# Start-up rework: order of the GpSimd constants, epsilon folded into the ScalarE square root, Newton step on VectorE, and filler matmuls to keep TensorE warm

A Trainium2 kernel in raw Bass, reviewed for correctness before it was run.

## The reference

~~~python
import numpy as np
import jax
import jax.numpy as jnp
def _softmax(x, axis=-1):
    return jax.nn.softmax(x, axis=axis)
def _gelu(x):
    return jax.nn.gelu(x, approximate=True)
def _silu(x):
    return jax.nn.silu(x)
def _sigmoid(x):
    return jax.nn.sigmoid(x)
def _layernorm(x, axis=-1, eps=1e-05):
    m = jnp.mean(x, axis=axis, keepdims=True)
    v = jnp.var(x, axis=axis, keepdims=True)
    return (x - m) / jnp.sqrt(v + eps)
def _scatter_add(tgt, idx, src, axis=0):
    return tgt.at[idx].add(src)
def _segment_sum(src, seg, n):
    return jax.ops.segment_sum(src, seg, n)
kernel_name = 'mk_recurrent_d1_jaxref_r8_f07194'
def setup_inputs(seed: int=0):
    np.random.seed(seed)
    _w = jnp.asarray
    def _L0_attn_setup():
        import jax, jax.numpy as jnp
        import numpy as np
        key = jax.random.key(seed)
        ks = jax.random.split(key, 5)
        B, S, D = (1, 512, 256)
        H, Dh = (16, 128)
        scale = 1.0 / np.sqrt(D).astype(np.float32)
        return {'x': jax.random.normal(ks[0], (B, S, D), dtype=jnp.float32), 'W_K': jax.random.normal(ks[1], (H, Dh, D), dtype=jnp.float32) * scale, 'W_Q': jax.random.normal(ks[2], (H, Dh, D), dtype=jnp.float32) * scale, 'W_V': jax.random.normal(ks[3], (H, Dh, D), dtype=jnp.float32) * scale, 'W_O': jax.random.normal(ks[4], (D, H * Dh), dtype=jnp.float32) * scale}
    _L0_attn_in = _L0_attn_setup()
    def _L0_ffn_setup():
        import jax, jax.numpy as jnp
        import numpy as np
        B_, S, D = (4, 512, 256)
        OUT = 256
        E, R = (8, 16)
        ALPHA = 32.0
        SCALING = ALPHA / R
        key = jax.random.key(seed)
        ks = jax.random.split(key, 6)
        x = jax.random.normal(ks[0], (B_, S, D), dtype=jnp.float32)
        W_base = jax.random.normal(ks[1], (OUT, D), dtype=jnp.float32) * D ** (-0.5)
        b_base = jax.random.normal(ks[2], (OUT,), dtype=jnp.float32) * 0.01
        router_W = jax.random.normal(ks[3], (E, D), dtype=jnp.float32) * D ** (-0.5)
        A = jax.random.normal(ks[4], (E, R, D), dtype=jnp.float32) * D ** (-0.5)
        Bw = jax.random.normal(ks[5], (E, OUT, R), dtype=jnp.float32) * 0.02
        return {'x': x, 'W_base': W_base, 'b_base': b_base, 'router_W': router_W, 'A': A, 'Bw': Bw}
    _L0_ffn_in = _L0_ffn_setup()
    _d = {'L0_attn_x': _L0_attn_in['x'], 'L0_attn_W_K': _L0_attn_in['W_K'], 'L0_attn_W_Q': _L0_attn_in['W_Q'], 'L0_attn_W_V': _L0_attn_in['W_V'], 'L0_attn_W_O': _L0_attn_in['W_O'], 'L0_ffn_W_base': _L0_ffn_in['W_base'], 'L0_ffn_b_base': _L0_ffn_in['b_base'], 'L0_ffn_router_W': _L0_ffn_in['router_W'], 'L0_ffn_A': _L0_ffn_in['A'], 'L0_ffn_Bw': _L0_ffn_in['Bw']}
    _x0 = _d['L0_attn_x']
    _d['L0_attn_x'] = jax.random.normal(jax.random.fold_in(jax.random.key(seed), 1), (1, 2048, 256), dtype=_x0.dtype)
    del _x0
    return _d
def reference(L0_attn_x, L0_attn_W_K, L0_attn_W_Q, L0_attn_W_V, L0_attn_W_O, L0_ffn_W_base, L0_ffn_b_base, L0_ffn_router_W, L0_ffn_A, L0_ffn_Bw):
    def _L0_attn_ref(x, W_K, W_Q, W_V, W_O):
        import jax, jax.numpy as jnp
        import numpy as np
        b, pos, d_model = x.shape
        d_head = W_K.shape[1]
        k = jnp.einsum('ihd,bpd->biph', W_K, x)
        q = jnp.einsum('ihd,bpd->biph', W_Q, x)
        v = jnp.einsum('ihd,bpd->biph', W_V, x)
        scores = jnp.einsum('biph,biqh->biqp', k, q)
        mask = jnp.tril(jnp.ones((pos, pos), dtype=x.dtype))
        masked = scores * mask - jnp.float32(10000000000.0) * (1.0 - mask)
        attn = jax.nn.softmax(masked / jnp.sqrt(jnp.float32(d_head)), axis=-1)
        z = jnp.einsum('biqp,biph->biqh', attn, v)
        z_flat = jnp.transpose(z, (0, 2, 1, 3)).reshape(b, pos, -1)
        out = jnp.einsum('df,bqf->bqd', W_O, z_flat)
        return out
    def _L0_ffn_ref(x, W_base, b_base, router_W, A, Bw):
        import jax, jax.numpy as jnp
        import numpy as np
        B_, S, D = (4, 512, 256)
        OUT = 256
        E, R = (8, 16)
        ALPHA = 32.0
        SCALING = ALPHA / R
        base_out = jnp.einsum('bsd,od->bso', x, W_base) + b_base
        logits = jnp.einsum('bsd,ed->bse', jax.lax.stop_gradient(x), router_W)
        routing_probs = jax.nn.softmax(logits, axis=-1)
        expert_idx = jnp.argmax(routing_probs, axis=-1)
        onehot = jax.nn.one_hot(expert_idx, E, dtype=x.dtype)
        h = jnp.einsum('bsd,erd->bser', x, A)
        h = h * onehot[..., None]
        delta = jnp.einsum('bser,eor->bso', h, Bw)
        return base_out + delta * SCALING
    x = L0_attn_x
    xn = _layernorm(x, axis=-1)
    s = _L0_attn_ref(xn, L0_attn_W_K, L0_attn_W_Q, L0_attn_W_V, L0_attn_W_O)
    g = _silu(_L0_ffn_ref(xn, L0_ffn_W_base, L0_ffn_b_base, L0_ffn_router_W, L0_ffn_A, L0_ffn_Bw))
    x = x + s * g
    return x
_drawn_inputs = setup_inputs
def setup_inputs(seed=0):
    import zlib
    import numpy as np
    out = dict(_drawn_inputs(seed))
    spreads = {}
    factors = {'L0_ffn_b_base': 25.325}
    for name, (base, spread) in spreads.items():
        noise = np.random.default_rng([zlib.crc32(name.encode()), seed]).standard_normal(out[name].shape)
        drawn = base * np.exp(spread * noise) if base else spread * noise
        out[name] = jnp.asarray(drawn.astype(out[name].dtype))
    for name, factor in factors.items():
        out[name] = (out[name] * factor).astype(out[name].dtype)
    return out
~~~

## The kernel before

This version passed the check below.

Parts that the change does not touch are left out, as marked.

~~~python
from collections import namedtuple
from contextlib import ExitStack
import concourse.bass as bass
from concourse import mybir
ALU = mybir.AluOpType
ACT = mybir.ActivationFunctionType
AX = mybir.AxisListType.X
F32 = mybir.dt.float32
F32R = mybir.dt.float32r
BF16 = mybir.dt.bfloat16
P = 128
TB = 4
BW = TB * P
LAG = 3
PROBS = LAG + 1
SCORE_BANKS = 3
SEED_AHEAD = 2
ORDER_LAG = 6
AUX_BANKS = 3
X_FIRST = 56
LORA_STEP = 49
MASKED = -1.0e10
SCALING = 2.0
EPS = 1e-5
Score = namedtuple("Score", "n head g kt")
Value = namedtuple("Value", "n head g kt")
RowMax = namedtuple("RowMax", "aux head g q c last")
Project = namedtuple("Project", "aux ev which head b")
ProjectV = namedtuple("ProjectV", "aux ev pair b half")
SplitZ = namedtuple("SplitZ", "gi")
Sums = namedtuple("Sums", "aux gi")
Out = namedtuple("Out", "aux gi half")
Normed = namedtuple("Normed", "aux ev c b")
Moments = namedtuple("Moments", "b")
Scale = namedtuple("Scale", "b")
Route = namedtuple("Route", "aux b half")
# ... lines 37 to 66 left out
SCHEDULE = (
# ... lines 68 to 78 left out
START = (
# ... lines 80 to 82 left out
FIRST = (
# ... lines 84 to 94 left out
LAST = (
# ... lines 96 to 139 left out
def attention_layer(nc, x, wqk, wv, wo, ffn_w, lora_b, bias, out):
    S, D = x.shape[1], x.shape[2]
    DC = D // P
    NT, NB = S // P, S // BW
    H = wqk.shape[1]
    PAIRS = H // 2
    E = 8
    R = lora_b.shape[0] // E
    FW = D + E + E * R
    SCALE = float(P) ** -0.5
    assert DC == 2 and NT == TB * NB and H % 2 == 0 and E * R == P
    plan, _, _ = plan_program(PAIRS, NB)
    TILES = 2 * TB * NB * (NB + 1) // 2
    GROUPS = 2 * NB
    with ExitStack() as ctx:
        def sb(name, shape, dt=F32):
            return ctx.enter_context(nc.sbuf_tensor(name, shape, dt))
        def sem(name):
            return ctx.enter_context(nc.semaphore(name))
        xT_hi, xT_lo = (sb(f"xT_{s}", [P, DC, S], F32R) for s in ("hi", "lo"))
        kT_hi, kT_lo = (sb(f"kT_{s}", [P, 6, BW], F32R) for s in ("hi", "lo"))
        qT_hi, qT_lo = (sb(f"qT_{s}", [P, NB, BW], F32R) for s in ("hi", "lo"))
# ... lines 162 to 173 left out
        wraw = sb("wraw", [P, 3, BW])
        wqk_hi, wqk_lo = (sb(f"wqk_{s}", [P, 2, 2, DC, P], F32R) for s in ("hi", "lo"))
        wv_hi, wv_lo = (sb(f"wv_{s}", [P, DC, 2 * P], F32R) for s in ("hi", "lo"))
        wo_hi, wo_lo = (sb(f"wo_{s}", [P, 2, D], F32R) for s in ("hi", "lo"))
        ident = sb("ident", [P, P])
        ident_bf = sb("ident_bf", [P, P], BF16)
        mask_bf = sb("mask_bf", [P, P], BF16)
        mask_rows = sb("mask_rows", [P, BW])
        zeros = sb("zeros", [P, P])
        wait_slot = sb("wait_slot", [P, AUX_BANKS])
        ones = sb("ones", [P, P])
        ones_r = sb("ones_r", [P, P], F32R)
        stats = sb("stats", [P, NT, 6])
        moments = sb("moments", [P, NT, 2])
        rstd = sb("rstd", [P, 6, NT])
        rank = sb("rank", [P, TB, E])
        warm = sb("warm", [P, 2])
        route = sb("route", [P, 6, TB, E])
        routed = sb("routed", [P, TB, E * R])
        rT_hi, rT_lo = (sb(f"rT_{s}", [P, TB, P], F32R) for s in ("hi", "lo"))
        gates = sb("gates", [P, 2, TB, D])
        ps = ctx.enter_context(nc.psum_tensor("ps", [P, 8, BW], F32))
        st = [ps[:, k, :] for k in range(SCORE_BANKS)]
        zb = [ps[:, SCORE_BANKS + k, :] for k in range(2)]
        aux = [ps[:, SCORE_BANKS + 2 + k, :] for k in range(AUX_BANKS)]
        max_dram = nc.dram_tensor("max_dram", (H * NB, BW), F32, kind="Internal").ap()
        x_in = [sem(f"x_in{b}") for b in range(NB)]
        wqk_in, wv_in, wo_in = sem("wqk_in"), sem("wv_in"), sem("wo_in")
        weight_hi = sem("weight_hi")
        wqk_ready, wv_ready, wo_ready = sem("wqk_ready"), sem("wv_ready"), sem("wo_ready")
        consts = sem("consts")
        made = sem("made")
        stats_done = sem("stats_done")
        moments_done = sem("moments_done")
        sqrt_done = sem("sqrt_done")
        normed = sem("normed")
        scaled = sem("scaled")
        aux_full = sem("aux_full")
        aux_hi = sem("aux_hi")
        aux_free = sem("aux_free")
        max_ready = sem("max_ready")
        max_out = sem("max_out")
        max_spread = [sem(f"max_spread{k}") for k in range(2)]
        max_ordered = sem("max_ordered")
        bits_set = sem("bits_set")
        seeded = sem("seeded")
        scores_ready = sem("scores_ready")
        probs_ready = sem("probs_ready")
        hi_ready = sem("hi_ready")
# ... lines 223 to 235 left out
        def k_slot(head, b):
            return NB + b if head % 2 and b < 2 else b
        scores = [job for job in plan if isinstance(job, Score)]
        first_tile = {job.head * NB + job.g: job.n for job in scores if job.kt == 0}
        gate_aux = {job.b: job.aux for job in plan if isinstance(job, Gate)}
        silus = [job.b for job in plan if isinstance(job, Silu)]
        out_aux = {(job.gi - GROUPS * PAIRS + NB, job.half): job.aux for job in plan if isinstance(job, Out)}
        max_blocks = [job.head * NB + job.g for job in plan if isinstance(job, RowMax) and job.last]
        order_at, tile = [], 0
        for job in plan:
# ... lines 246 to 251 left out
        def tiles_until(gi):
            return gi // GROUPS * TILES + sum(TB * (k % NB + 1) for k in range(gi % GROUPS + 1))
        def mm3(dst, w_hi, w_lo, m_hi, m_lo, first=True, last=True, seed=False):
            nc.tensor.matmul(dst, w_hi, m_hi, start=first, stop=False, skip_group_check=seed)
            nc.tensor.matmul(dst, w_hi, m_lo, start=False, stop=False, skip_group_check=seed)
# ... lines 257 to 283 left out
        def _(sp):
# ... lines 285 to 295 left out
            def ffn_weights():
# ... lines 297 to 301 left out
                sp.dma_start(wraw[:, 2, 0:D], lora_b).then_inc(ffn_in, 16)
                sp.dma_start(wraw[:, 2, D:2 * D], bias.partition_broadcast(P)).then_inc(ffn_in, 16)
            out_t = out[0].rearrange("(b t p) d -> b p t d", p=P, t=TB)
            blocks = 0
            for job in plan:
# ... lines 307 to 324 left out
                if at == 0:
                    weights(0, wqk, 2 * i + 1, wqk_ready, 2 * i + 1, wqk_in)
                if at == 1 and not last:
                    weights(1, wv, i + 1, wv_ready, i + 1, wv_in)
                if at == 10 and not last:
                    weights(2, wo, i + 1, wo_ready, i + 1, wo_in)
                if at == 12 and not last:
                    weights(0, wqk, 2 * i + 2, wqk_ready, 2 * i + 2, wqk_in)
                if at == 12 and last:
                    ffn_weights()
                if at == X_FIRST and last:
                    sp.wait_ge(seeded, tiles_until(GROUPS * PAIRS - 3))
                    sp.dma_start(x_copy(0), xt[0]).then_inc(x_again[0], 16)
                if at == TILES - 1 and last:
                    sp.wait_ge(seeded, PAIRS * TILES)
                    sp.dma_start(x_copy(2), xt[2]).then_inc(x_again[2], 16)
                    sp.wait_ge(lo_ready, PAIRS * TILES)
                    sp.wait_ge(sum_done, PAIRS * TILES)
                    for b in (1, 3):
                        sp.dma_start(x_copy(b), xt[b]).then_inc(x_again[b], 16)
            sp.wait_ge(stored, 2 * 16 * NB)
        @block.gpsimd
        def _(pool):
            def split_weights(raw, hi, lo, arrived, count, nth, ready):
                pool.wait_ge(arrived, count)
                nc.gpsimd.tensor_tensor(hi, raw, zeros[:, 0:1].broadcast_to([P, raw.shape[-1]]), ALU.add)\
                  .then_inc(weight_hi, 1)
                pool.wait_ge(weight_hi, nth)
                nc.gpsimd.tensor_tensor(lo, raw, f32(hi), ALU.subtract).then_inc(ready, 1)
            def flat(t):
                return t.rearrange("p a b -> p (a b)") if len(t.shape) == 3 else t.rearrange("p a b c -> p (a b c)")
            nc.gpsimd.memset(ident[:, :], 0.0).then_inc(made, 1)
            nc.gpsimd.memset(ident_bf[:, :], 0.0).then_inc(made, 1)
            nc.gpsimd.memset(mask_bf[:, :], 0.0).then_inc(made, 1)
            nc.gpsimd.memset(mask_rows[:, :], 0.0).then_inc(made, 1)
            nc.gpsimd.memset(zeros[:, :], 0.0)
            nc.gpsimd.memset(ones[:, :], 1.0).then_inc(made, 1)
            for e in range(E):
                nc.gpsimd.memset(rank[:, :, e:e + 1], float(E - e))
            pool.wait_ge(made, 5)
            diagonal = dict(compare_op=ALU.not_equal, base=0, pattern=[[-1, P]], channel_multiplier=1)
            nc.gpsimd.affine_select(out=ident[:, :], in_=ident[:, :], fill=1.0, **diagonal)
            nc.gpsimd.affine_select(out=ident_bf[:, :], in_=ident_bf[:, :], fill=1.0, **diagonal)
            nc.gpsimd.affine_select(out=mask_bf[:, :], in_=mask_bf[:, :], compare_op=ALU.is_ge, fill=MASKED,
                                    base=0, pattern=[[1, P]], channel_multiplier=-1)
            nc.gpsimd.affine_select(out=mask_rows[:, BW - P:], in_=mask_rows[:, BW - P:], compare_op=ALU.is_ge,
                                    fill=MASKED, base=0, pattern=[[-1, P]], channel_multiplier=1)
            nc.gpsimd.tensor_copy(ones_r[:, :], ones[:, :]).then_inc(consts, 1)
            split_weights(wraw[:, 0, :], flat(wqk_hi[:, 0]), flat(wqk_lo[:, 0]), wqk_in, 16, 1, wqk_ready)
            split_weights(wraw[:, 1, :], flat(wv_hi[:, :, :]), flat(wv_lo[:, :, :]), wv_in, 16, 2, wv_ready)
            his, finals = 2, 0
            for job in plan:
                if isinstance(job, Scale) and job.b:
                    pool.wait_ge(normed, TB + 4 * (job.b + 1))
                    for t in range(TB * job.b, TB * (job.b + 1)):
                        nc.gpsimd.tensor_scalar(acc[:, t, :], acc[:, t, :], moments[:, t, 0:1], rstd[:, 5, t:t + 1],
                                                ALU.subtract, ALU.mult).then_inc(scaled, 1)
                if isinstance(job, Final) and job.b < 2:
                    t, mine = TB * job.b + 2 * job.half, slice(2 * job.half, 2 * job.half + 2)
                    finals += 1
                    pool.wait_ge(gated, silus.index(job.b) + 1)
                    pool.wait_ge(aux_free, out_aux[job.b, job.half] + 1)
                    a = acc[:, t:t + 2, :]
                    nc.gpsimd.tensor_tensor(a, a, gated_rows(job.b)[:, mine, :], ALU.mult).then_inc(attended, 1)
                    pool.wait_ge(attended, finals)
                    pool.wait_ge(x_again[job.b], 16)
                    nc.gpsimd.tensor_tensor(a, a, x_copy(job.b)[:, mine, :], ALU.add).then_inc(result[job.b], 1)
                if not isinstance(job, Score):
                    continue
                n, c0 = job.n, columns(job)
                gi = job.head * NB + job.g
                total, tile = colsum[:, gi % 2, :], probs[:, n % PROBS, :]
                pool.wait_ge(probs_ready, n + 1)
                if job.kt == 0:
                    if job.g == 0:
                        nc.gpsimd.tensor_tensor(total[:, 0:P], tile[:, 0:P], zeros[:, :], ALU.add)
                elif job.kt == 1:
                    before = probs[:, (n - 1) % PROBS, :]
                    nc.gpsimd.tensor_tensor(total[:, c0:], before[:, c0:], tile[:, c0:], ALU.add)\
                      .then_inc(sum_done, 2)
                else:
                    pool.wait_ge(sum_done, n)
                    nc.gpsimd.tensor_tensor(total[:, c0:], total[:, c0:], tile[:, c0:], ALU.add)\
                      .then_inc(sum_done, 1)
                i, at, last = n // TILES, n % TILES, n // TILES == PAIRS - 1
# ... lines 410 to 417 left out
                if last:
                    for step, raw, w_hi, w_lo in (
                            (14, wraw[:, 0, 0:FW], flat(wqk_hi[:, 0])[:, 0:FW], flat(wqk_lo[:, 0])[:, 0:FW]),
                                                        (36, wraw[:, 1, 0:FW], flat(wv_hi[:, :, :])[:, 0:FW], flat(wv_lo[:, :, :])[:, 0:FW]),
                            (LORA_STEP, wraw[:, 2, 0:D], lora_hi, lora_lo)):
                        if at == step:
                            split_weights(raw, w_hi, w_lo, ffn_in, 64, his + 1, ffn_w_ready)
                            his += 1
                if at == TILES // 2 + 6 and not last:
                    split_weights(wraw[:, 0, :], flat(wqk_hi[:, 0]), flat(wqk_lo[:, 0]),
                                  wqk_in, 16 * (2 * i + 3), his + 1, wqk_ready)
                    his += 1
                if at == TILES // 2 + 14 and not last:
                    split_weights(wraw[:, 1, :], flat(wv_hi[:, :, :]), flat(wv_lo[:, :, :]),
                                  wv_in, 16 * (i + 2), his + 1, wv_ready)
                    his += 1
        @block.scalar
        def _(act):
            act.wait_ge(consts, 1)
            nc.scalar.activation(warm[:, 0:1], ones[:, 0:1], ACT.Sqrt)
            def order_maxima(gi):
                block = max_blocks.index(gi)
                act.wait_ge(max_spread[block % 2], 16 * (block // 2 + 1))
                if gi >= NB:
                    act.wait_ge(seeded, tiles_until(gi - NB))
                nc.scalar.activation(maxrow[:, gi % NB, :].rearrange("p (t n) -> p t n", t=TB),
                                     spread[:, block % 2, :].rearrange("p (n t) -> p t n", t=TB),
                                     ACT.Copy, scale=-1.0).then_inc(max_ordered, 1)
            def seed(job):
                if job.n >= SCORE_BANKS:
                    act.wait_ge(hi_ready, job.n - SCORE_BANKS + 1)
                if job.kt == 0:
                    act.wait_ge(max_ordered, max_blocks.index(job.head * NB + job.g) + 1)
                c0 = columns(job)
                nc.scalar.activation(st[job.n % SCORE_BANKS][:, c0:], maxrow[:, job.g, c0:], ACT.Copy)\
                  .then_inc(seeded, 1)
            ordered = 0
            for job in plan:
                if isinstance(job, Moments):
                    mine = slice(TB * job.b, TB * (job.b + 1))
                    act.wait_ge(moments_done, job.b + 1)
                    nc.scalar.activation(rstd[:, 1, mine], rstd[:, 0, mine], ACT.Sqrt).then_inc(sqrt_done, 1)
                    if job.b == NB - 1:
                        nc.scalar.activation(warm[:, 1:2], ones[:, 0:1], ACT.Exp)
                elif isinstance(job, (Normed, Project, ProjectV, RouteT)):
                    src, hi, _ = evacuated(job)
                    act.wait_ge(aux_full, job.aux + 1)
                    nc.scalar.activation(hi, src, ACT.Copy).then_inc(aux_hi, 1)
                elif isinstance(job, Score):
                    n, c0 = job.n, columns(job)
                    k = n % PROBS
                    while ordered < len(max_blocks) and order_at[ordered] <= n:
                        order_maxima(max_blocks[ordered])
                        ordered += 1
                    if n == 0:
                        act.wait_ge(bits_set, 1)
                        for ahead in scores[:SEED_AHEAD]:
                            seed(ahead)
                    act.wait_ge(scores_ready, n + 1)
                    if n >= PROBS:
                        act.wait_ge(sum_done, n - PROBS + 1)
                    src = st[n % SCORE_BANKS][:, c0:]
                    nc.scalar.activation(probs[:, k, c0:], src, ACT.Exp, scale=SCALE).then_inc(probs_ready, 1)
# ... lines 481 to 483 left out
                elif isinstance(job, SplitZ):
                    act.wait_ge(z_full, job.gi + 1)
                    nc.scalar.activation(z_hi[:, :], zb[job.gi % 2], ACT.Copy).then_inc(z_hi_ready, 1)
                elif isinstance(job, Silu):
                    act.wait_ge(aux_free, gate_aux[job.b] + 1)
                    if job.b >= 2:
                        act.wait_ge(hi_ready, PAIRS * TILES)
                    if job.b == 3:
                        act.wait_ge(z_lo_ready, GROUPS * PAIRS - 1)
                    nc.scalar.activation(gated_rows(job.b), gate(job.b), ACT.Silu).then_inc(gated, 1)
        @block.vector
        def _(dve):
            def block_moments(b):
                tiles = range(TB * b, TB * (b + 1))
                dve.wait_ge(x_in[b], 16)
                for t in tiles:
                    op = nc.vector.bn_stats(stats[:, t, :], acc[:, t, :])
                op.then_inc(stats_done, 1)
                dve.wait_ge(stats_done, 2 * b + 1)
                for t in tiles:
                    op = nc.vector.bn_aggr(moments[:, t, :], stats[:, t, :])
                op.then_inc(stats_done, 1)
                dve.wait_ge(stats_done, 2 * b + 2)
                nc.vector.tensor_scalar(rstd[:, 0, TB * b:TB * (b + 1)], moments[:, TB * b:TB * (b + 1), 1], EPS, None,
                                        ALU.add).then_inc(moments_done, 1)
            def scale_block(b):
                mine, done = slice(TB * b, TB * (b + 1)), TB * (b > 0) + 4 * b
                r, v = rstd[:, 2, mine], rstd[:, 0, mine]
                dve.wait_ge(sqrt_done, b + 1)
                nc.vector.reciprocal(r, rstd[:, 1, mine]).then_inc(normed, 1)
                dve.wait_ge(normed, done + 1)
                nc.vector.tensor_tensor(rstd[:, 3, mine], r, r, ALU.mult).then_inc(normed, 1)
                dve.wait_ge(normed, done + 2)
                nc.vector.scalar_tensor_tensor(rstd[:, 4, mine], rstd[:, 3, mine], -0.5, v, ALU.mult, ALU.mult)\
                  .then_inc(normed, 1)
                dve.wait_ge(normed, done + 3)
                nc.vector.scalar_tensor_tensor(rstd[:, 5, mine], rstd[:, 4, mine], 1.5, r, ALU.add, ALU.mult)\
                  .then_inc(normed, 1)
                if b:
                    return
                dve.wait_ge(normed, done + 4)
                for t in range(TB):
                    nc.vector.tensor_scalar(acc[:, t, :], acc[:, t, :], moments[:, t, 0:1], rstd[:, 5, t:t + 1],
                                            ALU.subtract, ALU.mult).then_inc(normed, 1)
            def lo_part(n, c0):
                k = n % PROBS
                dve.wait_ge(hi_ready, n + 1)
                nc.vector.tensor_tensor(p_lo[:, k, c0:], probs[:, k, c0:], f32(p_hi[:, k, c0:]), ALU.subtract)\
                  .then_inc(lo_ready, 1)
            def bcast(ap, k):
                return ap[:, :, None].broadcast_to([P, 2, k])
            def route_half(job):
                src = aux[job.aux % AUX_BANKS][:, 0:2 * (E + E * R)].rearrange("p (t n) -> p t n", t=2)
                logits, mine = src[:, :, 0:E], slice(2 * job.half, 2 * job.half + 2)
                step = 5 * (2 * job.b + job.half)
                dve.wait_ge(aux_full, job.aux + 1)
                def chain(op):
                    nonlocal step
                    step += 1
                    op.then_inc(routing, 1)
                    dve.wait_ge(routing, step)
                chain(nc.vector.reduce_max(route[:, 0, mine, 0], logits, axis=AX))
                chain(nc.vector.tensor_tensor(route[:, 1, mine], logits, bcast(route[:, 0, mine, 0], E), ALU.is_equal))
                chain(nc.vector.tensor_tensor(route[:, 2, mine], route[:, 1, mine], rank[:, mine, :], ALU.mult))
                chain(nc.vector.reduce_max(route[:, 3, mine, 0], route[:, 2, mine], axis=AX))
                chain(nc.vector.tensor_tensor(route[:, 4, mine], route[:, 2, mine], bcast(route[:, 3, mine, 0], E),
                                              ALU.is_equal))
                for t in range(2):
                    op = nc.vector.scalar_tensor_tensor(
                        routed[:, 2 * job.half + t, :].rearrange("p (e r) -> p e r", e=E),
                        src[:, t, E:].rearrange("p (e r) -> p e r", e=E), SCALING,
# ... lines 555 to 558 left out
            for job in plan:
# ... lines 560 to 563 left out
                elif isinstance(job, (Normed, Project, ProjectV, RouteT)):
                    src, hi, lo = evacuated(job)
                    dve.wait_ge(aux_hi, job.ev + 1)
                    nc.vector.tensor_tensor(lo, src, f32(hi), ALU.subtract).then_inc(aux_free, 1)
                elif isinstance(job, RowMax):
                    src = aux[job.aux % AUX_BANKS]
                    dst = partmax[:, job.g, job.q, job.c:job.c + 1]
                    dve.wait_ge(aux_full, job.aux + 1)
                    if job.c < job.g:
                        nc.vector.reduce_max(dst, src, axis=AX).then_inc(aux_free, 1)
                    else:
                        w = P * (job.q + 1)
                        k = job.aux % AUX_BANKS
                        nc.vector.memset(wait_slot[:, k:k + 1], 0.0)
                        nc.vector.tensor_tensor_reduce(
                            out=src[:, 0:w], in0=src[:, 0:w], in1=mask_rows[:, BW - w:], scale=1.0,
                            scalar=-3.0e38, op0=ALU.add, op1=ALU.max, accum_out=dst).then_inc(aux_free, 1)
                    if job.last:
                        dve.wait_ge(aux_free, job.aux + 1)
                        nc.vector.reduce_max(rowmax[:, job.g, :], partmax[:, job.g, :, 0:job.g + 1],
                                             axis=AX).then_inc(max_ready, 1)
# ... lines 585 to 588 left out
                elif isinstance(job, Value):
                    while waiting and waiting[0][0] <= job.n:
                        lo_part(*waiting.pop(0))
                elif isinstance(job, SplitZ):
                    dve.wait_ge(z_hi_ready, job.gi + 1)
                    nc.vector.tensor_tensor(z_lo[:, :], zb[job.gi % 2], f32(z_hi[:, :]), ALU.subtract)\
                      .then_inc(z_lo_ready, 1)
                elif isinstance(job, Sums):
                    dve.wait_ge(aux_full, job.aux + 1)
                    nc.vector.reduce_sum(sums[:, job.gi % 2, :],
                                         aux[job.aux % AUX_BANKS].rearrange("p (t n) -> p t n", t=TB), axis=AX)\
                      .then_inc(aux_free, 1)
                    dve.wait_ge(aux_free, job.aux + 1)
                    nc.vector.reciprocal(rinv[:, job.gi % 2, :], sums[:, job.gi % 2, :]).then_inc(rinv_ready, 1)
                elif isinstance(job, Out):
                    dve.wait_ge(aux_full, job.aux + 1)
                    if job.half == 0:
                        dve.wait_ge(rinv_ready, job.gi + 1)
                    for k in range(2):
                        q = 2 * job.half + k
                        dst = acc[:, TB * (job.gi % NB) + q, :]
                        src = aux[job.aux % AUX_BANKS][:, k * D:(k + 1) * D]
                        if job.gi < NB:
                            op = nc.vector.tensor_scalar(dst, src, rinv[:, job.gi % 2, q:q + 1], None, ALU.mult)
                        else:
                            op = nc.vector.scalar_tensor_tensor(dst, src, rinv[:, job.gi % 2, q:q + 1], dst,
                                                                ALU.mult, ALU.add)
                    op.then_inc(aux_free, 1)
                elif isinstance(job, Route):
                    route_half(job)
                elif isinstance(job, Gate):
                    dve.wait_ge(ffn_in, 64)
                    dve.wait_ge(aux_full, job.aux + 1)
                    if job.b == 1:
                        dve.wait_ge(ffn_w_ready, DC)
                    if job.b == 3:
                        dve.wait_ge(max_ordered, len(max_blocks))
                    nc.vector.tensor_tensor(
                        gate(job.b)[:, 2 * job.half:2 * job.half + 2, :],
                        aux[job.aux % AUX_BANKS].rearrange("p (t d) -> p t d", t=2),
                        wraw[:, 2, D:2 * D][:, None, :].broadcast_to([P, 2, D]), ALU.add).then_inc(aux_free, 1)
                elif isinstance(job, Final) and job.b >= 2:
                    t, mine = TB * job.b + 2 * job.half, slice(2 * job.half, 2 * job.half + 2)
                    finals += 1
                    dve.wait_ge(gated, silus.index(job.b) + 1)
                    dve.wait_ge(aux_free, out_aux[job.b, job.half] + 1)
                    a = acc[:, t:t + 2, :]
                    nc.vector.tensor_tensor(a, a, gated_rows(job.b)[:, mine, :], ALU.mult).then_inc(attended_late, 1)
                    dve.wait_ge(attended_late, finals)
                    dve.wait_ge(x_again[job.b], 16)
                    nc.vector.tensor_tensor(a, a, x_copy(job.b)[:, mine, :], ALU.add).then_inc(result[job.b], 1)
        @block.tensor
        def _(pe):
            pe.wait_ge(consts, 1)
            for bank in st:
                for q in range(TB):
                    op = nc.tensor.matmul(bank[:, q * P:(q + 1) * P], ones_r[:, :], ones_r[:, :], start=q == 0,
                                          stop=True, skip_group_check=True)
            op.then_inc(bits_set, 1)
            ffn_chunks = [(wqk_hi[:, 0].rearrange("p a b c -> p (a b c)"), wqk_lo[:, 0].rearrange("p a b c -> p (a b c)")),
                          (wv_hi[:, :, :].rearrange("p a b -> p (a b)"), wv_lo[:, :, :].rearrange("p a b -> p (a b)"))]
            made = {}
            for job in plan:
                if hasattr(job, "aux"):
                    dst = aux[job.aux % AUX_BANKS]
                    if job.aux >= AUX_BANKS:
                        pe.wait_ge(aux_free, job.aux - AUX_BANKS + 1)
                if isinstance(job, Normed):
                    for t in range(TB):
                        tok = TB * job.b + t
                        if job.b == 0:
                            pe.wait_ge(normed, 4 + t + 1)
                        else:
                            pe.wait_ge(scaled, TB * (job.b - 1) + t + 1)
                        op = nc.tensor.transpose(dst[:, t * P:(t + 1) * P],
                                                 acc[:, tok, job.c * P:(job.c + 1) * P], ident[:, :])
                    op.then_inc(aux_full, 1)
                    made["x", job.b] = job.aux
                elif isinstance(job, Project):
                    pe.wait_ge(wqk_ready, job.head + 1)
                    if job.head == 0:
                        pe.wait_ge(aux_free, made["x", job.b] + 1)
                    w, par = "qk".index(job.which), job.head % 2
                    cols = slice(job.b * BW, (job.b + 1) * BW)
                    for c in range(DC):
                        op = mm3(dst, wqk_hi[:, par, w, c, :], wqk_lo[:, par, w, c, :],
                                 xT_hi[:, c, cols], xT_lo[:, c, cols], c == 0, c == DC - 1)
                    op.then_inc(aux_full, 1)
                    made[job.which, job.head, job.b] = job.aux
                elif isinstance(job, ProjectV):
                    pe.wait_ge(wv_ready, job.pair + 1)
                    if job.pair == 0:
                        pe.wait_ge(aux_free, made["x", job.b] + 1)
                    for t in range(2):
                        tok = TB * job.b + 2 * job.half + t
                        tile = slice(tok * P, (tok + 1) * P)
                        for c in range(DC):
                            op = mm3(dst[:, t * 2 * P:(t + 1) * 2 * P], xT_hi[:, c, tile], xT_lo[:, c, tile],
                                     wv_hi[:, c, :], wv_lo[:, c, :], c == 0, c == DC - 1)
                    op.then_inc(aux_full, 1)
                    made["v", job.pair, job.b] = job.aux
                elif isinstance(job, RowMax):
                    if (job.head, job.g, job.c) not in made:
                        made[job.head, job.g, job.c] = job.aux
                        pe.wait_ge(aux_free, max(made["q", job.head, job.g], made["k", job.head, job.c]) + 1)
                    w = P * (job.q + 1) if job.c == job.g else BW
                    nc.tensor.matmul(dst[:, 0:w], qT_hi[:, job.g, job.q * P:(job.q + 1) * P],
                                     kT_hi[:, k_slot(job.head, job.c), 0:w], start=True, stop=True)\
                      .then_inc(aux_full, 1)
                elif isinstance(job, Score):
                    n, c0 = job.n, columns(job)
                    pe.wait_ge(seeded, n + 1)
                    dst = st[n % SCORE_BANKS][:, c0:]
                    slot, tile = k_slot(job.head, job.kt // TB), slice(P * (job.kt % TB), P * (job.kt % TB + 1))
                    op = mm3(dst, kT_hi[:, slot, tile], kT_lo[:, slot, tile], qT_hi[:, job.g, c0:],
                             qT_lo[:, job.g, c0:], False, True, seed=True)
                    if job.kt // TB == job.g:
                        op = nc.tensor.matmul(dst[:, 0:P], ident_bf[:, :], mask_bf[:, :], start=False, stop=True,
                                              skip_group_check=True)
                    op.then_inc(scores_ready, 1)
                elif isinstance(job, Value):
                    n, c0 = job.n, columns(job)
                    gi, k = job.head * NB + job.g, n % PROBS
                    if job.head % 2 == 0 and job.kt == TB * job.g:
                        pe.wait_ge(aux_free, made["v", job.head // 2, job.kt // TB] + 1)
                    pe.wait_ge(lo_ready, n + 1)
                    dst = zb[gi % 2][:, c0:]
                    cols = slice(P * (job.head % 2), P * (job.head % 2 + 1))
# ... lines 717 to 720 left out
                elif isinstance(job, Route):
                    if job.b == job.half == 0:
                        pe.wait_ge(ffn_w_ready, DC)
                    for t in range(2):
                        tok = TB * job.b + 2 * job.half + t
# ... lines 726 to 731 left out
                elif isinstance(job, RouteT):
                    pe.wait_ge(aux_free, made["r", job.b] + 1)
                    for t in range(TB):
                        op = nc.tensor.transpose(dst[:, t * P:(t + 1) * P], routed[:, t, :], ident[:, :])
                    op.then_inc(aux_full, 1)
                    made["T", job.b] = job.aux
                elif isinstance(job, Gate):
                    pe.wait_ge(aux_free, made["T", job.b] + 1)
                    if job.b == job.half == 0:
                        pe.wait_ge(ffn_w_ready, DC + 1)
                    for t in range(2):
                        tok, col = TB * job.b + 2 * job.half + t, dst[:, t * D:(t + 1) * D]
# ... lines 744 to 749 left out
                elif isinstance(job, Sums):
                    pe.wait_ge(sum_done, tiles_until(job.gi))
                    for q in range(TB):
                        op = nc.tensor.transpose(dst[:, q * P:(q + 1) * P], colsum[:, job.gi % 2, q * P:(q + 1) * P],
                                                 ident[:, :])
                    op.then_inc(aux_full, 1)
                elif isinstance(job, Out):
                    pe.wait_ge(wo_ready, job.gi // GROUPS + 1)
                    pe.wait_ge(z_lo_ready, job.gi + 1)
                    for k in range(2):
                        tile = slice((2 * job.half + k) * P, (2 * job.half + k + 1) * P)
# ... lines 761 to 763 left out
def kernel(L0_attn_x, L0_attn_W_K, L0_attn_W_Q, L0_attn_W_V, L0_attn_W_O, L0_ffn_W_base, L0_ffn_b_base,
# ... lines 765 to 771 left out
    DC = D // 128
# ... lines 773 to 780 left out
    E, R, _ = L0_ffn_A.shape
# ... lines 782 to 788 left out
    args = [nc.dram_tensor(f"{n}_dram", a.shape, mybir.dt.from_np(a.dtype), kind="ExternalInput").ap()
            for n, a in arrays.items()]
    out = nc.dram_tensor("out_dram", x.shape, mybir.dt.from_np(x.dtype), kind="ExternalOutput").ap()
# ... lines 792 to 795 left out
~~~

## The change

The change shortens the time before the first projection. GpSimd now makes `ones` and `ones_r` first and signals them with their own semaphore, so TensorE can set the PSUM bits and run filler matmuls into an idle bank while LayerNorm is still running. Epsilon moves into the bias of the Sqrt activation and into a fused step of the Newton refinement, which removes one VectorE instruction per block and one semaphore. GpSimd holds its weight splits back until block 0 is normalised, so the two engines do not contend.

~~~diff
--- before.py
+++ after.py
@@ -17,8 +17,10 @@
 SEED_AHEAD = 2
 ORDER_LAG = 6
 AUX_BANKS = 3
 X_FIRST = 56
+BUSY_FIRST = 18
+BUSY_NEXT = 9
 LORA_STEP = 49
 MASKED = -1.0e10
 SCALING = 2.0
 EPS = 1e-5
@@ -186,8 +188,9 @@
         stats = sb("stats", [P, NT, 6])
         moments = sb("moments", [P, NT, 2])
         rstd = sb("rstd", [P, 6, NT])
         rank = sb("rank", [P, TB, E])
+        eps = sb("eps", [P, 1])
         warm = sb("warm", [P, 2])
         route = sb("route", [P, 6, TB, E])
         routed = sb("routed", [P, TB, E * R])
         rT_hi, rT_lo = (sb(f"rT_{s}", [P, TB, P], F32R) for s in ("hi", "lo"))
@@ -200,12 +203,11 @@
         x_in = [sem(f"x_in{b}") for b in range(NB)]
         wqk_in, wv_in, wo_in = sem("wqk_in"), sem("wv_in"), sem("wo_in")
         weight_hi = sem("weight_hi")
         wqk_ready, wv_ready, wo_ready = sem("wqk_ready"), sem("wv_ready"), sem("wo_ready")
-        consts = sem("consts")
+        consts, ones_ready = sem("consts"), sem("ones_ready")
         made = sem("made")
         stats_done = sem("stats_done")
-        moments_done = sem("moments_done")
         sqrt_done = sem("sqrt_done")
         normed = sem("normed")
         scaled = sem("scaled")
         aux_full = sem("aux_full")
@@ -352,14 +354,17 @@
                 pool.wait_ge(weight_hi, nth)
                 nc.gpsimd.tensor_tensor(lo, raw, f32(hi), ALU.subtract).then_inc(ready, 1)
             def flat(t):
                 return t.rearrange("p a b -> p (a b)") if len(t.shape) == 3 else t.rearrange("p a b c -> p (a b c)")
+            nc.gpsimd.memset(ones[:, :], 1.0).then_inc(made, 1)
+            nc.gpsimd.memset(eps[:, :], EPS)
+            pool.wait_ge(made, 1)
+            nc.gpsimd.tensor_copy(ones_r[:, :], ones[:, :]).then_inc(ones_ready, 1)
             nc.gpsimd.memset(ident[:, :], 0.0).then_inc(made, 1)
             nc.gpsimd.memset(ident_bf[:, :], 0.0).then_inc(made, 1)
             nc.gpsimd.memset(mask_bf[:, :], 0.0).then_inc(made, 1)
             nc.gpsimd.memset(mask_rows[:, :], 0.0).then_inc(made, 1)
             nc.gpsimd.memset(zeros[:, :], 0.0)
-            nc.gpsimd.memset(ones[:, :], 1.0).then_inc(made, 1)
             for e in range(E):
                 nc.gpsimd.memset(rank[:, :, e:e + 1], float(E - e))
             pool.wait_ge(made, 5)
             diagonal = dict(compare_op=ALU.not_equal, base=0, pattern=[[-1, P]], channel_multiplier=1)
@@ -367,10 +372,10 @@
             nc.gpsimd.affine_select(out=ident_bf[:, :], in_=ident_bf[:, :], fill=1.0, **diagonal)
             nc.gpsimd.affine_select(out=mask_bf[:, :], in_=mask_bf[:, :], compare_op=ALU.is_ge, fill=MASKED,
                                     base=0, pattern=[[1, P]], channel_multiplier=-1)
             nc.gpsimd.affine_select(out=mask_rows[:, BW - P:], in_=mask_rows[:, BW - P:], compare_op=ALU.is_ge,
-                                    fill=MASKED, base=0, pattern=[[-1, P]], channel_multiplier=1)
-            nc.gpsimd.tensor_copy(ones_r[:, :], ones[:, :]).then_inc(consts, 1)
+                                    fill=MASKED, base=0, pattern=[[-1, P]], channel_multiplier=1).then_inc(consts, 1)
+            pool.wait_ge(normed, 4 + TB)
             split_weights(wraw[:, 0, :], flat(wqk_hi[:, 0]), flat(wqk_lo[:, 0]), wqk_in, 16, 1, wqk_ready)
             split_weights(wraw[:, 1, :], flat(wv_hi[:, :, :]), flat(wv_lo[:, :, :]), wv_in, 16, 2, wv_ready)
             his, finals = 2, 0
             for job in plan:
@@ -432,9 +437,9 @@
                                   wv_in, 16 * (i + 2), his + 1, wv_ready)
                     his += 1
         @block.scalar
         def _(act):
-            act.wait_ge(consts, 1)
+            act.wait_ge(ones_ready, 1)
             nc.scalar.activation(warm[:, 0:1], ones[:, 0:1], ACT.Sqrt)
             def order_maxima(gi):
                 block = max_blocks.index(gi)
                 act.wait_ge(max_spread[block % 2], 16 * (block // 2 + 1))
@@ -454,10 +459,11 @@
             ordered = 0
             for job in plan:
                 if isinstance(job, Moments):
                     mine = slice(TB * job.b, TB * (job.b + 1))
-                    act.wait_ge(moments_done, job.b + 1)
-                    nc.scalar.activation(rstd[:, 1, mine], rstd[:, 0, mine], ACT.Sqrt).then_inc(sqrt_done, 1)
+                    act.wait_ge(stats_done, 2 * job.b + 2)
+                    nc.scalar.activation(rstd[:, 1, mine], moments[:, mine, 1], ACT.Sqrt, bias=eps[:, 0:1])\
+                      .then_inc(sqrt_done, 1)
                     if job.b == NB - 1:
                         nc.scalar.activation(warm[:, 1:2], ones[:, 0:1], ACT.Exp)
                 elif isinstance(job, (Normed, Project, ProjectV, RouteT)):
                     src, hi, _ = evacuated(job)
@@ -502,20 +508,17 @@
                 dve.wait_ge(stats_done, 2 * b + 1)
                 for t in tiles:
                     op = nc.vector.bn_aggr(moments[:, t, :], stats[:, t, :])
                 op.then_inc(stats_done, 1)
-                dve.wait_ge(stats_done, 2 * b + 2)
-                nc.vector.tensor_scalar(rstd[:, 0, TB * b:TB * (b + 1)], moments[:, TB * b:TB * (b + 1), 1], EPS, None,
-                                        ALU.add).then_inc(moments_done, 1)
             def scale_block(b):
                 mine, done = slice(TB * b, TB * (b + 1)), TB * (b > 0) + 4 * b
-                r, v = rstd[:, 2, mine], rstd[:, 0, mine]
+                r, v = rstd[:, 2, mine], moments[:, mine, 1]
                 dve.wait_ge(sqrt_done, b + 1)
                 nc.vector.reciprocal(r, rstd[:, 1, mine]).then_inc(normed, 1)
                 dve.wait_ge(normed, done + 1)
-                nc.vector.tensor_tensor(rstd[:, 3, mine], r, r, ALU.mult).then_inc(normed, 1)
+                nc.vector.scalar_tensor_tensor(rstd[:, 3, mine], r, -0.5, r, ALU.mult, ALU.mult).then_inc(normed, 1)
                 dve.wait_ge(normed, done + 2)
-                nc.vector.scalar_tensor_tensor(rstd[:, 4, mine], rstd[:, 3, mine], -0.5, v, ALU.mult, ALU.mult)\
+                nc.vector.scalar_tensor_tensor(rstd[:, 4, mine], v, EPS, rstd[:, 3, mine], ALU.add, ALU.mult)\
                   .then_inc(normed, 1)
                 dve.wait_ge(normed, done + 3)
                 nc.vector.scalar_tensor_tensor(rstd[:, 5, mine], rstd[:, 4, mine], 1.5, r, ALU.add, ALU.mult)\
                   .then_inc(normed, 1)
@@ -638,17 +641,23 @@
                     dve.wait_ge(x_again[job.b], 16)
                     nc.vector.tensor_tensor(a, a, x_copy(job.b)[:, mine, :], ALU.add).then_inc(result[job.b], 1)
         @block.tensor
         def _(pe):
-            pe.wait_ge(consts, 1)
+            pe.wait_ge(ones_ready, 1)
             for bank in st:
                 for q in range(TB):
                     op = nc.tensor.matmul(bank[:, q * P:(q + 1) * P], ones_r[:, :], ones_r[:, :], start=q == 0,
                                           stop=True, skip_group_check=True)
             op.then_inc(bits_set, 1)
+            def keep_busy(times):
+                for _ in range(times):
+                    nc.tensor.matmul(aux[2], ones_r[:, :], ones_r[:, None, :].broadcast_to([P, TB, P]), start=True,
+                                     stop=True)
+            keep_busy(BUSY_FIRST)
             ffn_chunks = [(wqk_hi[:, 0].rearrange("p a b c -> p (a b c)"), wqk_lo[:, 0].rearrange("p a b c -> p (a b c)")),
                           (wv_hi[:, :, :].rearrange("p a b -> p (a b)"), wv_lo[:, :, :].rearrange("p a b -> p (a b)"))]
             made = {}
+            pe.wait_ge(consts, 1)
             for job in plan:
                 if hasattr(job, "aux"):
                     dst = aux[job.aux % AUX_BANKS]
                     if job.aux >= AUX_BANKS:
@@ -663,8 +672,10 @@
                         op = nc.tensor.transpose(dst[:, t * P:(t + 1) * P],
                                                  acc[:, tok, job.c * P:(job.c + 1) * P], ident[:, :])
                     op.then_inc(aux_full, 1)
                     made["x", job.b] = job.aux
+                    if job.b == 0 and job.c == DC - 1:
+                        keep_busy(BUSY_NEXT)
                 elif isinstance(job, Project):
                     pe.wait_ge(wqk_ready, job.head + 1)
                     if job.head == 0:
                         pe.wait_ge(aux_free, made["x", job.b] + 1)
~~~

## The check

The check is the build for the chip, then a run in the instruction-level simulator with its race detector on. The run must end, and the outputs must be finite and agree with the reference within bounds. The ways it can end:

A. it passes
B. a data race: two accesses to the same memory (SBUF, PSUM or DRAM) that nothing orders, a PSUM bank conflict among them
C. a semaphore race: a wait that different increments can meet, or an increment or clear that is not ordered with a wait and can change what the wait sees
D. deadlock or hang: instructions wait on each other for ever, whether the build finds the cycle, the simulator stops, or the run times out
E. NaN or inf turns up in an output or on the way
F. wrong values: finite, but they differ from the reference by more than the check allows
G. a read of memory that was never written or still holds another tile's data, or an access out of bounds
H. the build refuses the kernel: no space, an operand or instruction that the hardware rules do not allow, or a check of the builder such as low-precision accumulation
I. the chip stops the program with an error

## The review, before the run

**Order of the GpSimd constants (least trusted).** `made` still gets five increments, but in a new order: `ones` (1), `ident` (2), `ident_bf` (3), `mask_bf` (4), `mask_rows` (5). `pool.wait_ge(made, 1)` covers `ones`, and `pool.wait_ge(made, 5)` covers the four tensors that `affine_select` edits in place.

`zeros` is the doubtful one. `nc.gpsimd.memset(zeros[:, :], 0.0)` carries no increment. Before the change, the `ones` memset followed it and carried the fifth increment, so `made >= 5` also proved that `zeros` had been written. Now `mask_rows`, issued before `zeros`, brings `made` to 5.

The first reader of `zeros` is `tensor_tensor(hi, raw, zeros[:, 0:1].broadcast_to(...))` in the first `split_weights`, also on Pool. The waits in between are these:
- `made >= 5` is met before `zeros`.
- `normed >= 8` comes from VectorE. It depends on `x_in`, `stats_done` and `sqrt_done`, and through ScalarE on `ones_ready`. `ones_ready` is also raised before `zeros`.
- `wqk_in >= 16` is an input DMA that nothing shown ties to the constants.

The last `affine_select` increments `consts` after `zeros`, but Pool never waits on `consts`, and `normed` does not depend on it. So no semaphore orders the write before the read.

Whether Pool program order is enough is the open question. The two accesses touch the same partitions, and in real time they are far apart. However, the kernel guards every other same-engine dependency:
- `weight_hi` exists only to order `hi` before `lo` on Pool.
- `sum_done` and `attended` do the same job on Pool.
- `max_ordered` guards `maxrow` on ScalarE.
- `routing` guards the chain on VectorE.

That pattern points to a detector that does not accept issue order as completion. After the first `weight_hi` wait, later reads of `zeros` are covered.

**`eps`.** It is written before the `ones_r` copy that raises `ones_ready`, and ScalarE waits on `ones_ready`. The old code already relied on a later Pool increment covering earlier Pool writes (`ident` under `consts`). Safe.

**`rank`, `mask_rows`, identities.** The last `affine_select` now raises `consts`. PE waits on it before the plan, and VectorE reaches these tensors only after `aux_full`. Safe.

**LayerNorm semaphores.** `stats_done` rises by 2 per block, so `2 * job.b + 2` is the end of block b's `bn_aggr`. VectorE reads `moments[:, mine, 1]` only after `sqrt_done`, which follows that. `normed` reaches 4 + 4 = 8 after block 0, so the Pool wait is met. The later `TB + 4 * (b + 1)` counts are unchanged.

**Deadlock.** Block 0's statistics, Sqrt and scaling need only `x_in` and `ones_ready`. `consts` is raised before Pool blocks on `normed`. No cycle is visible.

**Numerics.** `-0.5*r*r`, then `(v + EPS)` times that, then `(… + 1.5) * r` is the same Newton step. Sqrt gets `var + eps` through its bias. Safe.

**Filler matmuls.** `aux[2]` is bank 3 + 2 + 2 = 7. Both bursts precede the first job with aux 2, assuming block 0's two `Normed` jobs take aux 0 and 1. `start=True, stop=True` leaves no open group, the next PE job overwrites the bank, and no other engine reads it before then. PE writes land in issue order, as the Trainium skill's page "PSUM — Partial Sum Buffer" states. The moving operand is 4 × 128 = 512 columns, exactly one bank. The 3-D operand against a 2-D output is a small build risk.

**Space.** `eps` adds 4 bytes per partition. One semaphore is added and one removed.

Chances: A 23%, B 65%, C 1%, D 2%, E 1%, F 2%, G 1%, H 4%, I 1%.

Forecast: B

## The result

The version failed with a data race.

~~~text
RaceCondition: Single-core race (core 0)
READ(zeros) without proper synchronization with prior op WRITE(zeros) which is Pool instruction #12, but this READ is only synchronized with Pool instructions through #11.
Prior Instruction I-477 :  PL Memset out=[dt.float32@zeros_set:[[128, 128], [1, 128]]] mode=Const constant=0 
Current Instruction I-501 :  PL TensorTensor wait:S[wqk_in]>=16 out=[dt.float32r@wqk_hi_set:[[1024, 128], [1, 512]]] in=[dt.float32@wraw_set:[[1536, 128], [1, 512]], dt.float32@zeros_set:[[128, 128], [0, 512]]] op=AluOpType.add  update:S[weight_hi]++1
~~~

## The repair

A later version passed the same check. Against the failing version:

~~~diff
--- before.py
+++ after.py
@@ -357,22 +357,22 @@
                 return t.rearrange("p a b -> p (a b)") if len(t.shape) == 3 else t.rearrange("p a b c -> p (a b c)")
             nc.gpsimd.memset(ones[:, :], 1.0).then_inc(made, 1)
             nc.gpsimd.memset(eps[:, :], EPS)
             pool.wait_ge(made, 1)
             nc.gpsimd.tensor_copy(ones_r[:, :], ones[:, :]).then_inc(ones_ready, 1)
             nc.gpsimd.memset(ident[:, :], 0.0).then_inc(made, 1)
             nc.gpsimd.memset(ident_bf[:, :], 0.0).then_inc(made, 1)
             nc.gpsimd.memset(mask_bf[:, :], 0.0).then_inc(made, 1)
             nc.gpsimd.memset(mask_rows[:, :], 0.0).then_inc(made, 1)
-            nc.gpsimd.memset(zeros[:, :], 0.0)
+            nc.gpsimd.memset(zeros[:, :], 0.0).then_inc(made, 1)
             for e in range(E):
                 nc.gpsimd.memset(rank[:, :, e:e + 1], float(E - e))
-            pool.wait_ge(made, 5)
+            pool.wait_ge(made, 6)
             diagonal = dict(compare_op=ALU.not_equal, base=0, pattern=[[-1, P]], channel_multiplier=1)
             nc.gpsimd.affine_select(out=ident[:, :], in_=ident[:, :], fill=1.0, **diagonal)
             nc.gpsimd.affine_select(out=ident_bf[:, :], in_=ident_bf[:, :], fill=1.0, **diagonal)
             nc.gpsimd.affine_select(out=mask_bf[:, :], in_=mask_bf[:, :], compare_op=ALU.is_ge, fill=MASKED,
                                     base=0, pattern=[[1, P]], channel_multiplier=-1)
             nc.gpsimd.affine_select(out=mask_rows[:, BW - P:], in_=mask_rows[:, BW - P:], compare_op=ALU.is_ge,
                                     fill=MASKED, base=0, pattern=[[-1, P]], channel_multiplier=1).then_inc(consts, 1)
             pool.wait_ge(normed, 4 + TB)
             split_weights(wraw[:, 0, :], flat(wqk_hi[:, 0]), flat(wqk_lo[:, 0]), wqk_in, 16, 1, wqk_ready)
~~~

## Why

**The fault.** `zeros` is written on Pool by `nc.gpsimd.memset(zeros[:, :], 0.0)`, which raises no semaphore. The first reader of `zeros` is `tensor_tensor(hi, raw, zeros[:, 0:1].broadcast_to(...))` in the first `split_weights`, also on Pool. The simulator does not take Pool issue order as proof that the write has finished, so a wait must supply that proof.

Before the change, the order of the memsets supplied it. The increments of `made` were `ident` (1), `ident_bf` (2), `mask_bf` (3), `mask_rows` (4), then the unsignalled `zeros`, then `ones` (5). `pool.wait_ge(made, 5)` was met only by an instruction that came after `zeros`.

The change moved `nc.gpsimd.memset(ones[:, :], 1.0).then_inc(made, 1)` to the front. The count is still five, but the fifth increment now comes from `mask_rows`, the instruction just before `zeros`.

**The message.** It names the `zeros` memset as Pool instruction #12 and says that the read is synchronised only "through #11". With `mask_rows` directly in front of `zeros`, #11 is the `mask_rows` memset, the fifth increment of `made`. The reader is the TensorTensor that waits on `S[wqk_in]>=16` and updates `S[weight_hi]`, which is the `hi` step of the first split.

The other waits on the way reach no further. `pool.wait_ge(normed, 4 + TB)` leads through VectorE and ScalarE back to `ones_ready`, which is raised before `zeros` is written. `wqk_in` comes from a DMA. `consts` is raised after `zeros`, but Pool does not wait on it before the read.

**The repair.** Two lines do the work, and both are needed:
- `nc.gpsimd.memset(zeros[:, :], 0.0).then_inc(made, 1)` makes `zeros` the sixth increment.
- `pool.wait_ge(made, 6)` waits for it.

If only the increment were added, the fifth would still be `mask_rows` and the race would remain. If only the count were raised to 6, nothing would raise the sixth and Pool would wait for ever. Neither half was run alone.

This cures the fault, since it adds the missing order between write and read rather than hiding the read. The printed diff changes nothing else, and the repaired version passed. The epsilon bias, the reordered Newton step, the filler matmuls, the split of `consts` from `ones_ready` and the wait on `normed` all stayed in place, so none of them fails this check.

**Not settled.** A `pool.wait_ge(consts, 1)` before the first split should also order the pair, because `consts` is raised by a later Pool instruction than the `zeros` memset. That is not run. The start of the tool's Pool numbering is not shown, but the argument needs only that #11 and #12 are neighbours.

## On a chip

Harm on a chip looks unlikely, though no chip run is shown. The Trainium skill's page "GPSIMD Engine Reference" warns of stale reads when a Pool instruction reads partitions that a different Q7 core wrote in the preceding one; here each core reads only its own partitions of `zeros`, and the code puts the `rank` memsets, four `affine_select` calls and three waits (`made`, `normed`, `wqk_in`) between write and read. The page does not promise that the same-core case is safe, so the missing wait is still a real gap in the ordering.

## The review in hindsight

The review named the pair, the cause and the letter. The deciding step was to list the increments of `made` in their new order and to ask which instruction supplies the fifth: "Now `mask_rows`, issued before `zeros`, brings `made` to 5." It then followed the other waits, `normed` and `wqk_in`, back to their sources and found that neither passes through the `zeros` memset.

What it could not prove was that the detector does not accept Pool issue order as completion. It argued this from the kernel's habit of guarding same-engine dependencies, with `weight_hi` as the closest example, and the tool message confirmed it. Its clearance of `eps`, the semaphore counts, the numerics and the filler matmuls is borne out for this check by the repaired version, which kept all of them and passed. One phrase is too wide: "the kernel guards every other same-engine dependency" does not hold on TensorE, where the accumulating matmuls in `mm3` follow one another with no wait. The verdict did not rest on TensorE.

## What to carry to other kernels

When instructions that raise a shared counter are reordered, write out which instruction supplies each count and check what the awaited value now proves. An instruction without its own increment may have been covered only because a signalled one followed it on the same engine; an unchanged total says nothing about that. In this simulator a read on the same Pool engine needs a wait that reaches its writer, or an explicit drain, between the two; here eight `rank` memsets and four `affine_select` calls between the two did not replace it.
